# A change to a kernel

A Trainium2 kernel in raw Bass. Each change is traced through the code before it is run; then its result is given, and at the end why.

## The inputs

From the reference program:

~~~python
kernel_name = 'mk_flamingo_gated_d4_seqx_r8_96be85'
~~~

The reference program's inputs, by name, type and shape:

~~~text
x: float32 [4, 256, 256]
ctx_1024: float32 [4, 256, 128]
g_xattn: float32 [4]
g_ffn: float32 [4]
L0_xattn_Wq: float32 [128, 128]
L0_xattn_bq: float32 [128]
L0_xattn_Wk: float32 [128, 128]
L0_xattn_bk: float32 [128]
L0_ffn_gate_w: float32 [64, 256]
L0_ffn_w_gate: float32 [64, 256, 128]
L0_ffn_w_up: float32 [64, 256, 128]
L0_ffn_w_down: float32 [64, 128, 256]
L1_xattn_in_proj_w: float32 [256, 128]
L1_xattn_conv_w: float32 [256, 4]
L1_xattn_conv_b: float32 [256]
L1_xattn_x_proj_w: float32 [40, 256]
L1_xattn_dt_proj_w: float32 [256, 8]
L1_xattn_dt_proj_b: float32 [256]
L1_xattn_A_log: float32 [256, 16]
L1_xattn_D: float32 [256]
L1_ffn_A: float32 [64, 16, 256]
L1_ffn_B: float32 [64, 256, 16]
L1_ffn_W: float32 [256, 256]
L1_ffn_bias: float32 [256]
L2_xattn_Wq: float32 [256, 2048]
L2_xattn_Wk: float32 [128, 2048]
L2_xattn_Wv: float32 [128, 2048]
L2_xattn_Wo: float32 [2048, 256]
L2_xattn_gq: float32 [128]
L2_xattn_gk: float32 [128]
L2_ffn_Wr: float32 [8, 256]
L2_ffn_Wg: float32 [8, 176, 256]
L2_ffn_Wu: float32 [8, 176, 256]
L2_ffn_Wd: float32 [8, 256, 176]
L2_ffn_Wsg: float32 [352, 256]
L2_ffn_Wsu: float32 [352, 256]
L2_ffn_Wsd: float32 [256, 352]
L3_xattn_in_proj_w: float32 [256, 128]
L3_xattn_conv_w: float32 [256, 1, 4]
L3_xattn_conv_b: float32 [256]
L3_xattn_x_proj_w: float32 [40, 256]
L3_xattn_dt_proj_w: float32 [256, 8]
L3_xattn_dt_proj_b: float32 [256]
L3_xattn_A_log: float32 [256, 16]
L3_xattn_D: float32 [256]
L3_ffn_gate_w: float32 [32, 256]
L3_ffn_Wg: float32 [32, 256, 96]
L3_ffn_Wu: float32 [32, 256, 96]
L3_ffn_Wd: float32 [32, 96, 256]
L3_ffn_cWg: float32 [16, 256, 128]
L3_ffn_cWu: float32 [16, 256, 128]
L3_ffn_cWd: float32 [16, 128, 256]
~~~

## The kernel

This version passes the check below. Parts that the changes do not touch are left out, as marked.

~~~python
from contextlib import ExitStack
import concourse.bass as bass
from concourse import mybir
F32 = mybir.dt.float32
BF16 = mybir.dt.bfloat16
I32 = mybir.dt.int32
U32 = mybir.dt.uint32
ALU = mybir.AluOpType
ACT = mybir.ActivationFunctionType
AX_X = mybir.AxisListType.X
ds = bass.ds
P = 128
B, S, D = 4, 256, 256
C = 128
T = B * S
NT = T // P
HD = D // P
TPB = S // P
HALF = 512
# ... lines 20 to 22 left out
SSM_AT = 16800
ARENA = 32768
# ... lines 25 to 41 left out
def flamingo_kernel(nc, A, out):
    with ExitStack() as ctx:
        def sb(name, shape, dt=F32):
            return ctx.enter_context(nc.sbuf_tensor(name, shape, dt))
# ... lines 46 to 48 left out
        bank = [ctx.enter_context(nc.psum_tensor(f"bank{i}", [P, HALF], F32)) for i in range(8)]
# ... lines 50 to 53 left out
        ident = sb("ident", [P, P])
# ... lines 55 to 62 left out
        def area(at, *shape):
            n = 1
            for k in shape:
                n *= k
            assert at + n <= ARENA, (at, n)
            v = arena[:, at:at + n]
            if len(shape) == 2:
                v = v.rearrange("p (a b) -> p a b", a=shape[0])
            elif len(shape) == 3:
                v = v.rearrange("p (a b c) -> p a b c", a=shape[0], b=shape[1])
            return v
# ... lines 74 to 97 left out
        def prep_sp(sp):
# ... lines 99 to 105 left out
            sp.dma_start(gates[:, 0, :], A["g_xattn"].rearrange("(a n) -> a n", a=1).to_broadcast([P, LAYERS])).then_inc(s_ld_g, 16)
            sp.dma_start(gates[:, 1, :], A["g_ffn"].rearrange("(a n) -> a n", a=1).to_broadcast([P, LAYERS])).then_inc(s_ld_g, 16)
# ... lines 108 to 114 left out
        def prep_pe(pe, first, last_group):
            if first == 0:
                pe.wait_ge(s_const, 2)
            for n in range(first, last_group):
                blocks, dst = prep_groups[n]
                if n == 0:
                    pe.wait_ge(s_ld_ctx, 16)
# ... lines 122 to 128 stand in the diff
                at = 0
                for src in blocks:
                    rows = src.shape[0]
# ... lines 132 to 134 left out
        def prep_act(act, first, last_group):
            for n in range(first, last_group):
                blocks, dst = prep_groups[n]
                act.wait_ge(s_prep_t, n + 1)
                nc.scalar.copy(dst, bank[n % 2][0:dst.shape[0], 0:dst.shape[1]]).then_inc(s_prep, 1)
# ... lines 140 to 183 left out
        DI, DS, DR, DC = 256, 16, 8, 4
        HC = DI // P
        NB = 4
        GB = DS // NB
        GROUPS = B * GB * HC
        PAD = 4 + S
        bc_rows = nc.dram_tensor("bc_rows", [2, B, 2 * DS, S], F32, kind="Internal").ap()
        ssm_y = sb("ssm_y", [P, 2, B, HC, S])
        at = SSM_AT
# ... lines 193 to 202 left out
        at = ssm_tmp
# ... lines 204 to 221 left out
        s_ld_ssm = sem("s_ld_ssm")
# ... lines 223 to 240 left out
        s_ssm_sum = sem("s_ssm_sum")
# ... lines 242 to 248 stand in the diff
            ([dt_rows[:, m, c, :] for m in range(2) for c in range(HC)], dtT[:, :, :].rearrange("p a b -> p (a b)")),
        ]
        def ssm_loads_sp(sp):
            for m, name in enumerate(SSM):
# ... lines 253 to 260 left out
                    (ssm_A[:, m, :, :], A[name + "A_log"].rearrange("(c p) n -> p c n", p=P)),
# ... lines 262 to 269 stand in the diff
        def ssm_bank(i):
            return bank[4 + i]
        def ssm_in_pe(pe, m):
            if m:
                pe.wait_ge(s_ssm_y, B * HC)
                pe.wait_ge(s_f0_ye, PAIRS)
# ... lines 276 to 281 left out
        def ssm_in_act(act, m):
            if m:
                act.wait_ge(s_ssm_sum, GROUPS)
# ... lines 285 to 294 left out
        def ssm_in_dve(dve, m):
# ... lines 296 to 302 stand in the diff
            v = ssm_v[:, c, :].rearrange("p (b l) -> p b l", b=B)
# ... lines 304 to 327 left out
        def ssm_dt_act(act, m):
# ... lines 329 to 333 left out
            for c in range(HC):
                nc.scalar.activation(ssm_y[:, m, :, c, :], ssm_u[:, c, :].rearrange("p (b l) -> p b l", b=B), ACT.Copy,
                                     scale=ssm_par[:, 2, m, c:c + 1])
                for h in range(2):
                    cols = slice(h * HALF, (h + 1) * HALF)
                    act.wait_ge(s_sp_dtp, 4 * m + 2 * c + h + 1)
                    bias = ssm_par[:, 1, m, c:c + 1]
# ... lines 341 to 369 left out
        def ssm_load_sp(sp, m, b, g):
            n = m * B * GB + b * GB + g
            sp.wait_ge(s_ssm_in, HC * (n - 1))
            sp.wait_ge(s_ssm_hC, HC * (n - 1))
            if g == 0 and isinstance(b, int) and b == 0:
                sp.wait_ge(s_sp_bc, 16 * (m + 1))
                sp.wait_ge(s_sp_done, m + 1)
            for k in range(2):
                ssm_row_sp(sp, m, b, g, k)
# ... lines 379 to 395 left out
        def ssm_in_product(dve, m, b, j):
            g, c = j // HC, j % HC
            q = m * GROUPS + b * GB * HC + j
            turns = (m * B + b) * (GB // 2) + g // 2
            dve.wait_ge(s_ssm_B[g % 2], turns * 16 + 16)
            if not (isinstance(b, int) and m == 0 and b == 0 and j < 1):
                dve.wait_ge(s_ssm_h, q)
            nc.vector.tensor_tensor(ssm_in.rearrange("p (n l) -> p n l", n=NB),
                                    ssm_B[:, g % 2, :].rearrange("p (n l) -> p n l", n=NB),
                                    ssm_du[:, c, ds(b * S, S)].unsqueeze(1).to_broadcast([P, NB, S]),
                                    ALU.mult).then_inc(s_ssm_in, 1)
        def ssm_scan(dve, m, b, j):
            q = m * GROUPS + b * GB * HC + j
            dve.wait_ge(s_ssm_in, q + 1)
            dve.wait_ge(s_ssm_decay, q + 1)
            if not (isinstance(b, int) and m == 0 and b == 0 and j < 2):
                dve.wait_ge(s_ssm_hC, q - 1)
            nc.vector.tensor_tensor_scan(ssm_h[:, j % 2, :], ssm_decay[:, j % 2, :], ssm_in, 0.0,
                                         ALU.mult, ALU.add).then_inc(s_ssm_h, 1)
# ... lines 415 to 459 left out
        def ssm_out_dve(dve, m, b):
            for c in range(HC):
                dve.wait_ge(s_ssm_red, b * GB * HC + (GB - 1) * HC + c + 1)
                row = ssm_y[:, m, ds(b, 1), c, :].rearrange("p a l -> p (a l)")
                nc.vector.tensor_tensor(row, row, ssm_acc[:, c, :], ALU.add).then_inc(s_ssm_red_y, 1)
# ... lines 465 to 632 left out
        PAIRS = E0 // 2
        RING, WRING, TURN = 4, 8, 8
# ... lines 635 to 638 left out
        at = 0
# ... lines 640 to 689 left out
        s_f0_w = [sem(f"s_f0_w{r}") for r in range(WRING)]
# ... lines 691 to 716 left out
        share, spent, f0_work = sum(cost) / PAIRS, 0.0, [[] for n in range(PAIRS)]
# ... lines 718 to 916 left out
            def step(n, r, m):
                act.wait_ge(s_f0_T, n + 1)
                if n >= 2:
                    act.wait_ge(s_f0_gu, n - 1)
                nc.scalar.copy(f0_xgT[:, m, :], bank[m][:, :]).then_inc(s_f0_xgT, 1)
# ... lines 922 to 1048 left out
        l1_free = F0_W + NT * S
# ... lines 1050 to 1059 left out
        s_l1_ld = sem("s_l1_ld")
# ... lines 1061 to 1064 left out
        s_l1_mv = sem("s_l1_mv")
# ... lines 1066 to 1080 left out
        def turn_pe(pe, groups, banks, written, copied, loads={}):
            for n, (blocks, dst) in enumerate(groups):
                if n in loads:
                    (loaded, base), count = loads[n]
                    pe.wait_ge(loaded, base + count)
                if n >= 2:
                    pe.wait_ge(copied[0], copied[1] + n - 1)
                at = 0
                for src in blocks:
                    rows = src.shape[0]
                    last = nc.tensor.transpose(bank[banks[n % 2]][0:src.shape[1], at:at + rows], src, ident[0:rows, 0:rows])
                    at += rows
                last.then_inc(written[0], 1)
        def turn_act(act, groups, banks, written, copied):
            for n, (blocks, dst) in enumerate(groups):
                act.wait_ge(written[0], written[1] + n + 1)
                nc.scalar.copy(dst, bank[banks[n % 2]][0:dst.shape[0], 0:dst.shape[1]]).then_inc(copied[0], 1)
# ... lines 1098 to 1183 left out
            def add(i):
                dve.wait_ge(s_l1_out, i + 1)
                V.scalar_tensor_tensor(out=x[:, i, :], in0=bank[i % 2][:, 0:D], scalar=tanh_g[:, 1, 1:2], in1=x[:, i, :],
                                       op0=ALU.mult, op1=ALU.add).then_inc(s_l1_x, 1)
                norm_stats(dve, (i,), s_l1_x, i + 1)
# ... lines 1189 to 1210 left out
        H, HB = 16, 4
        L2_SCALE_EPS = EPS * P
        at = l1_free + 2 * AR + K1 * A1
# ... lines 1214 to 1244 left out
        s_x_wo_ld = sem("s_x_wo_ld")
        s_x_wk = [(s_f0_w[4 + r], 48 * PAIRS // WRING) for r in range(2)]
        s_x_vo = [(s_f0_w[6 + r], 48 * PAIRS // WRING) for r in range(2)]
        (s_x_K, s_x_Kc, s_x_ksq, s_x_kve, s_x_rk, s_x_khat, s_x_kt, s_x_kTc, s_x_q, s_x_qc, s_x_qsq, s_x_ss,
         s_x_qve, s_x_rq, s_x_S, s_x_top, s_x_max, s_x_exp, s_x_inv, s_x_M, s_x_Pt, s_x_PTc, s_x_O, s_x_Oc, s_x_wo,
         s_x_add) = (sem("s_x_" + n) for n in (
# ... lines 1251 to 1253 left out
        def after(eng, sem_, value):
            if not (isinstance(value, int) and value <= 0):
                if isinstance(sem_, tuple):
# ... lines 1257 to 1262 stand in the diff
            sp.dma_start(x_gqk[:, 0:1], A["L2_xattn_gq"].rearrange("(p a) -> p a", a=1)).then_inc(s_x_g, 16)
# ... lines 1264 to 1280 left out
            def head(i, k):
                h = i * HB + k
                if beyond(h + 2):
                    return
                sp.wait_ge(s_x_K, 2 * h + 2)
                load_k(h + 2, k % 2)
                sp.wait_ge(s_x_q, 2 * h + 2)
# ... lines 1288 to 1303 stand in the diff
                for p in range(2):
# ... lines 1305 to 1336 left out
            def keys_turn(g, r):
                pe.wait_ge(s_x_khat, g + 1)
                for n in range(2):
# ... lines 1340 to 1344 left out
                    for t in range(4):
                        last = nc.tensor.transpose(bank[n][:, t * P:(t + 1) * P], x_k[:, NT * r + 4 * n + t, :], ident[:, :])
                    last.then_inc(s_x_kt, 1)
            def piece(i, k, b):
# ... lines 1349 to 1354 stand in the diff
                    queries(h + 1, r, 1, turns)
                elif b == 1:
# ... lines 1357 to 1365 left out
            def scores(s, h, r, b):
                if b % 2 == 0:
                    pe.wait_ge(s_x_qc, 2 * h + b // 2 + 1)
                    pe.wait_ge(s_x_kTc, 2 * h + b // 2 + 1)
# ... lines 1370 to 1401 left out
            def step(i, k, b, ago=2):
                h = i * HB + k
                s = i * (HB * B) + (k * B + b)
                scores(s, h, k % 2, b)
                if ago >= 1:
                    turned(s - 1, (b - 1) % B)
                if ago >= 2:
                    back = b < 2
                    project_out(s - 2, h - back, (k - back) % 2, (b - 2) % B)
                piece(i, k, b)
                if ago >= 1:
                    mixed(s - 1, (b - 1) % B)
            pe.wait_ge(s_l1_mv, NT)
# ... lines 1415 to 1417 left out
# ... lines 1418 to 1433 stand in the diff
            mixed(end - 1, B - 1)
            project_out(end - 1, H - 1, (H - 1) % 2, B - 1)
        def x_act(act):
            def keys_copy(g, r, banks):
                for p in range(2):
                    act.wait_ge(s_x_K, 2 * g + p + 1)
                    after(act, s_x_kt, 2 * g - 2)
                    nc.scalar.copy(x_k[:, NT * r + 4 * p:NT * r + 4 * p + 4, :],
                                   bank[banks[p]][:, :].rearrange("p (t n) -> p t n", t=4)).then_inc(s_x_Kc, 1)
            def keys_squares(g, r, n):
                act.wait_ge(s_x_Kc, 2 * g + n + 1)
                after(act, s_x_kve, g)
                for t in range(4 * n, 4 * n + 4):
                    last = nc.scalar.activation(x_ksq[:, t, :], x_k[:, NT * r + t, :], ACT.Square,
                                                accum_out=x_kss[:, t:t + 1])
                last.then_inc(s_x_ksq, 1)
            def queries_copy(g, r, n):
                act.wait_ge(s_x_q, 2 * g + n + 1)
                after(act, s_x_S, 4 * g - (4 if n else 6))
                nc.scalar.copy(x_qT[:, r, n * HALF:(n + 1) * HALF], bank[2][:, :]).then_inc(s_x_qc, 1)
# ... lines 1454 to 1457 left out
            def wv_copy(g):
                after(act, s_x_vT, g + 1)
                after(act, s_x_M, g)
                nc.scalar.copy(x_wvT, bank[0][:, 0:P]).then_inc(s_x_vTc[0], 1)
# ... lines 1462 to 1466 left out
            def keys_turn_copy(g, r):
                if isinstance(g, int) and g == 0:
                    act.wait_ge(s_x_gqk, 1)
                for n in range(2):
                    act.wait_ge(s_x_kt, 2 * g + n + 1)
                    after(act, s_x_S, 4 * g - 4)
                    nc.scalar.activation(x_kT[:, r, n * HALF:(n + 1) * HALF], bank[n][:, :], ACT.Copy,
                                         scale=x_gqk[:, 0:1]).then_inc(s_x_kTc, 1)
            def piece(i, k, b):
# ... lines 1476 to 1481 stand in the diff
                    queries_copy(h + 1, r, 1)
                    if h >= 0 if isinstance(h, int) else True:
# ... lines 1484 to 1494 left out
            def turned_copy(s, b):
                act.wait_ge(s_x_Pt, s + 1)
                after(act, s_x_O, s - 1)
                nc.scalar.copy(x_PT[:, b % 2, :], bank[6][:, :]).then_inc(s_x_PTc, 1)
            def step(i, k, b, first=False):
# ... lines 1500 to 1504 left out
                for t in range(TPB):
                    last = nc.scalar.activation(x_P[:, b % 2, t * S:(t + 1) * S], bank[4 + b % 2][:, t * S:(t + 1) * S], ACT.Exp,
                                                bias=x_nb[:, b % 2, t:t + 1], scale=x_rq[:, k % 2, TPB * b + t:TPB * b + t + 1],
# ... lines 1508 to 1515 stand in the diff
            norm_act(act, 3)
# ... lines 1517 to 1532 stand in the diff
# ... lines 1533 to 1550 left out
            def add(s, b):
                dve.wait_ge(s_x_wo, s + 1)
                dve.wait_ge(s_x_inv, s + 1)
                after(dve, s_x_add, s)
                for t in range(TPB):
                    row = x[:, TPB * b + t, :]
                    last = V.scalar_tensor_tensor(out=row, in0=bank[3][:, t * D:(t + 1) * D], scalar=x_inv[:, b, t:t + 1], in1=row,
                                                  op0=ALU.mult, op1=ALU.add)
                last.then_inc(s_x_add, 1)
            def step(i, k, b, ago=2):
                h = i * HB + k
                s = i * (HB * B) + (k * B + b)
                par = b % 2
# ... lines 1564 to 1567 left out
                V.tensor_reduce(x_top[:, par, :], bank[4 + par][:, :].rearrange("p (t n) -> p t n", t=TPB), AX_X, ALU.max,
                                negate=True).then_inc(s_x_top, 1)
                dve.wait_ge(s_x_top, s + 1)
                for t in range(TPB):
                    last = V.tensor_scalar(x_nb[:, par, t:t + 1], x_top[:, par, t:t + 1],
                                           x_rq[:, k % 2, TPB * b + t:TPB * b + t + 1], None, ALU.mult)
# ... lines 1574 to 1605 stand in the diff
            inverse(end - 1, B - 1)
            add(end - 2, B - 2)
# ... lines 1608 to 1614 stand in the diff
# ... lines 1615 to 1625 left out
            def head(i, k, final=False):
# ... lines 1627 to 1666 stand in the diff
# ... lines 1667 to 1670 left out
        g_w = sb("g_w", [P, NT, E2])
        g_wT = ssm_y[0:E2, 0, :, :, :].rearrange(
            "p b c l -> p (b c l)")[:, 0:T]
# ... lines 1674 to 1709 stand in the diff
            while f < (e + 1) * F2:
# ... lines 1711 to 1809 stand in the diff
                last = V.max(g_best[:, i, :], g_p[:, i, :])
# ... lines 1811 to 1815 left out
            for i in range(NT):
                last = V.tensor_tensor(g_eq[:, i, :, :], iota_e[:, 0:E2].unsqueeze(1).to_broadcast([P, K2, E2]),
                                       g_idxf[:, i, 0:K2].unsqueeze(2).to_broadcast([P, K2, E2]), ALU.is_equal)
            dve_link(last)
# ... lines 1820 to 1852 stand in the diff
        TILES = T * K3 // P + E3
        assert TILES == E0 and F3S == P
        at = 0
        e_w = arena[:, at:at + E3 * HD * 2 * F3].rearrange(
            "p (e h n) -> p e h n", e=E3, h=HD); at += E3 * HD * 2 * F3
        e_cw = arena[:, at:at + E3S * HD * 2 * F3S].rearrange("p (e h n) -> p e h n", e=E3S, h=HD); at += E3S * HD * 2 * F3S
        e_wd = area(at, E3, D); at += E3 * D
        e_cwd = area(at, E3S, D); at += E3S * D
# ... lines 1861 to 1904 left out
        s_e_xg = [(s, 2 * 16 * PAIRS // RING) for s in s_f0_xg] + [(sem(f"s_e_xg{r}"), 0) for r in range(4, XR)]
        s_e_T, s_e_xgT, s_e_gu, s_e_sg, s_e_mul, s_e_Ht, s_e_d, s_e_ye = (
            (s, PAIRS) for s in (s_f0_T, s_f0_xgT, s_f0_gu, s_f0_sg, s_f0_h, s_f0_act, s_f0_d, s_f0_ye))
        s_e_hTc = (s_x_O, H * B)
        s_e_st = [(sem(f"s_e_st{r}"), 0) for r in range(4)]
# ... lines 1910 to 1925 stand in the diff
# ... lines 1926 to 2042 left out
            def step(t, k, turns):
                if k == 0:
                    read.clear()
                if not (static(t) and t + 1 >= TILES):
                    turn(t + 1, (k + 1) % XR, turns + (k + 1) // XR)
                if not (static(t) and t >= TILES):
                    gate_up(t, k % 4, k)
                if not (static(t) and not 0 <= t - 1 < TILES):
                    h_turn(t - 1, (k - 1) % 4)
                if not (static(t) and t < 2):
                    down(t - 2, (k - 2) % 4, k - 2)
# ... lines 2054 to 2088 left out
            def step(t, k, turns):
                if not (static(t) and t + 1 >= TILES):
                    xgT_copy(t + 1, (k + 1) % 4)
                if not (static(t) and t >= TILES):
                    silu(t, k % 4)
                if not (static(t) and not 0 <= t - 1 < TILES):
                    hT_copy(t - 1, (k - 1) % 4)
# ... lines 2096 to 2186 left out
            def step(t, k, turns):
                if not (static(t) and t >= TILES):
                    mult(t, k % 4)
                if not (static(t) and t < 2):
                    evict(t - 2, (k - 2) % 4, turns * (XR // 4) + (k - 2) // 4)
# ... lines 2192 to 2204 left out
        dve_link, pool_link, act_link = Link(nc.vector, s_dve), Link(nc.gpsimd, s_pool), Link(nc.scalar, s_act)
# ... lines 2206 to 2216 left out
        def _(pool):
# ... lines 2218 to 2224 left out
            l1_pool(pool)
# ... lines 2226 to 2231 stand in the diff
        def _(act):
# ... lines 2233 to 2272 left out
def kernel(**inputs):
# ... lines 2274 to 2284 left out
    for i, (shape, dtype) in enumerate(_OUTS):
        dt = _mybir.dt.from_np(_np.dtype(dtype))
        outs.append(nc.dram_tensor(f"out_{i}_dram", shape, dt, kind="ExternalOutput").ap())
# ... lines 2288 to 2290 left out
~~~

## The check

Each version is built for the chip and then run in the instruction-level simulator with its race detector on. The run must end, and the outputs must be finite and agree with the reference within bounds. A version can fail by a data race, a semaphore race, a deadlock, NaN or inf, wrong values, a read of memory that it has not written, or a refusal by the build. The simulator fills memory that was never written with NaN and refuses most reads of bytes that still belong to an earlier tile.

## Change 1, to the kernel above

~~~diff
--- before.py
+++ after.py
@@ -122,7 +122,7 @@
                 if n == 2:
                     pe.wait_ge(s_ld_w0, 16 * N_W0)
                 if n == 4:
-                    pe.wait_ge(s_ld_ssm, 16 * 16)
+                    pe.wait_ge(s_ld_ssm, 16 * 18)
                     pe.wait_ge(s_yT, NT // 2)
                 if n >= 2:
                     pe.wait_ge(s_prep, n - 1)
@@ -242,7 +242,13 @@
         s_ssm_y = sem("s_ssm_y")
         s_ssm_red = sem("s_ssm_red")
         s_ssm_red_y = sem("s_ssm_red_y")
+        g_wr = sb("g_wr", [8, D])
+        e_gw = sb("e_gw", [32, D])
+        g_wrT = sb("g_wrT", [P, HD, 8])
+        e_gwT = sb("e_gwT", [P, HD, 32])
         prep_groups += [
+            ([g_wr[:, h * P:(h + 1) * P] for h in range(HD)], g_wrT[:, :, :].rearrange("p h e -> p (h e)")),
+            ([e_gw[:, h * P:(h + 1) * P] for h in range(HD)], e_gwT[:, :, :].rearrange("p h e -> p (h e)")),
             ([win_rows[:, m, c, :] for m in range(2) for c in range(HC)], winT[:, :, :].rearrange("p a b -> p (a b)")),
             ([xp_rows[:, m, c * P:(c + 1) * P] for m in range(2) for c in range(HC)],
              xpT[:, :, :].rearrange("p a b -> p (a b)")),
@@ -262,8 +268,10 @@
                 ]
                 for dst, src in loads:
                     sp.dma_start(dst, src).then_inc(s_ld_ssm, 16)
+            sp.dma_start(g_wr[:, :], A["L2_ffn_Wr"]).then_inc(s_ld_ssm, 16)
+            sp.dma_start(e_gw[:, :], A["L3_ffn_gate_w"]).then_inc(s_ld_ssm, 16)
         def ssm_A_act(act):
-            act.wait_ge(s_ld_ssm, 16 * 16)
+            act.wait_ge(s_ld_ssm, 16 * 18)
             flat = ssm_A[:, :, :, :].rearrange("p m c n -> p (m c n)")
             act_link(nc.scalar.activation(flat, flat, ACT.Exp))
             nc.scalar.mul(flat, flat, -1.0).then_inc(s_A, 1)
@@ -296,7 +304,7 @@
             if m:
                 dve.wait_ge(s_ssm_sum, GROUPS)
             else:
-                dve.wait_ge(s_ld_ssm, 16 * 16)
+                dve.wait_ge(s_ld_ssm, 16 * 18)
             dve_link(nc.vector.memset(ssm_pad[:, :, 0:DC - 1], 0.0))
         def ssm_conv_dve(dve, m, c, taps):
             dve.wait_ge(s_sp_pad, 4 * m + 2 * c + 2)
@@ -1257,6 +1265,8 @@
                     eng.wait_ge(sem_[0], sem_[1] + value)
                 else:
                     eng.wait_ge(sem_, value)
+        def x_group(h):
+            return divmod(h, GB * HC)
         def beyond(g):
             return isinstance(g, int) and g >= H
         def x_sp(sp):
@@ -1288,16 +1298,13 @@
                 load_q(h + 2, k % 2)
                 sp.wait_ge(s_x_M, h + 1)
                 load_vo(h + 2, k % 2)
-            for k in range(HB):
-                ssm_load_sp(sp, 1, 0, k)
-                head(0, k)
-            with sp.Fori(1, H // HB - 1) as i:
-                for k in range(HB):
-                    ssm_load_sp(sp, 1, i, k)
-                    head(i, k)
-            for k in range(HB):
-                ssm_load_sp(sp, 1, B - 1, k)
-                head(H // HB - 1, k)
+            for g in range(3):
+                g_load_sp(sp, g)
+            for h in range(H):
+                if h % HC == 0:
+                    b, j = x_group(h)
+                    ssm_load_sp(sp, 1, b, j // HC)
+                head(h // HB, h % HB)
         def x_pe(pe):
             def keys(g, r, banks, turns):
                 after(pe, s_x_wk[r], turns * 16 + 16)
@@ -1349,6 +1356,8 @@
                 h = i * HB + k
                 r, turns = (k + 1) % 2, i * (HB // 2) + (k + 1) // 2
                 if beyond(h + 1):
+                    if b < 3:
+                        g_turn_pe(pe, b, (0, 1))
                     return
                 if b == 0:
                     wv_turn(h + 1, r, turns)
@@ -1418,16 +1427,9 @@
             queries(0, 0, 0, 0)
             for b in range(B):
                 piece(0, -1, b)
-            for k in range(HB):
+            for h in range(H):
                 for b in range(B):
-                    step(0, k, b, ago=k * B + b)
-            with pe.Fori(1, H // HB - 1) as i:
-                for k in range(HB):
-                    for b in range(B):
-                        step(i, k, b)
-            for k in range(HB):
-                for b in range(B):
-                    step(H // HB - 1, k, b)
+                    step(h // HB, h % HB, b, ago=min(h * B + b, 2))
             end = H * B
             turned(end - 1, B - 1)
             project_out(end - 2, H - 1, (H - 1) % 2, B - 2)
@@ -1476,6 +1478,8 @@
                 h = i * HB + k
                 r = (k + 1) % 2
                 if beyond(h + 1):
+                    if b < 3:
+                        g_turn_act(act, b, (0, 1))
                     return
                 if b == 0:
                     wv_copy(h + 1)
@@ -1508,8 +1512,8 @@
                                                 accum_out=x_sum[:, b, t:t + 1])
                 last.then_inc(s_x_exp, 1)
                 piece(i, k, b)
-                if b % 2 == 0:
-                    ssm_act(act, 1, i, 2 * k + b // 2)
+                if b == 1:
+                    ssm_act(act, 1, *x_group(i * HB + k))
             keys_copy(0, 0, (4, 5))
             keys_squares(0, 0, 0)
             keys_squares(0, 0, 1)
@@ -1517,16 +1521,9 @@
             queries_copy(0, 0, 0)
             for b in range(B):
                 piece(0, -1, b)
-            for k in range(HB):
+            for h in range(H):
                 for b in range(B):
-                    step(0, k, b, first=(k == 0 and b == 0))
-            with act.Fori(1, H // HB - 1) as i:
-                for k in range(HB):
-                    for b in range(B):
-                        step(i, k, b)
-            for k in range(HB):
-                for b in range(B):
-                    step(H // HB - 1, k, b)
+                    step(h // HB, h % HB, b, first=(h == 0 and b == 0))
             turned_copy(H * B - 1, B - 1)
         def x_dve(dve):
             V = nc.vector
@@ -1574,32 +1571,25 @@
                 last.then_inc(s_x_max, 1)
                 if ago >= 1:
                     inverse(s - 1, (b - 1) % B)
-                if par:
-                    ssm_scan(dve, 1, i, 2 * k + b // 2)
-                else:
-                    ssm_in_product(dve, 1, i, 2 * k + b // 2)
+                if b == 2:
+                    ssm_in_product(dve, 1, *x_group(h))
+                elif b == 3:
+                    ssm_scan(dve, 1, *x_group(h))
                 if ago >= 2:
                     add(s - 2, (b - 2) % B)
                 if b == 1 and not beyond(h + 1):
                     krms(h + 1)
                 if b == 2 and not beyond(h + 1):
                     qrms(h + 1)
-                if b == 1 and k == 0 and not (isinstance(i, int) and i == 0):
-                    ssm_out_dve(dve, 1, i - 1)
+                if b == 1 and h and x_group(h)[1] == 0:
+                    ssm_out_dve(dve, 1, x_group(h)[0] - 1)
                 if ago >= 1:
                     mixed_copy(s - 1, (b - 1) % B)
             krms(0)
             qrms(0)
-            for k in range(HB):
+            for h in range(H):
                 for b in range(B):
-                    step(0, k, b, ago=k * B + b)
-            with dve.Fori(1, H // HB - 1) as i:
-                for k in range(HB):
-                    for b in range(B):
-                        step(i, k, b)
-            for k in range(HB):
-                for b in range(B):
-                    step(H // HB - 1, k, b)
+                    step(h // HB, h % HB, b, ago=min(h * B + b, 2))
             end = H * B
             norm_stats(dve, range(0, TPB), s_x_add, end - 3)
             norm_stats(dve, range(TPB, 2 * TPB), s_x_add, end - 2)
@@ -1608,7 +1598,6 @@
             norm_stats(dve, range(2 * TPB, 3 * TPB), s_x_add, end - 1)
             mixed_copy(end - 1, B - 1)
             add(end - 1, B - 1)
-            ssm_out_dve(dve, 1, B - 1)
             norm_stats(dve, range(3 * TPB, 4 * TPB), s_x_add, end)
         def x_pool(pool):
             def krms(g, r):
@@ -1627,40 +1616,24 @@
                 h = i * HB + k
                 if not final:
                     krms(h + 1, (k + 1) % 2)
-                ssm_out_pool(pool, 1, i, 2 * k)
-                if not final:
                     qrms(h + 1, (k + 1) % 2)
-                ssm_out_pool(pool, 1, i, 2 * k + 1)
+                ssm_out_pool(pool, 1, *x_group(h))
             krms(0, 0)
             qrms(0, 0)
-            for k in range(HB):
-                head(0, k)
-            with pool.Fori(1, H // HB - 1) as i:
-                for k in range(HB):
-                    head(i, k)
-            for k in range(HB):
-                head(H // HB - 1, k, final=(k == HB - 1))
+            for h in range(H):
+                head(h // HB, h % HB, final=(h == H - 1))
         E2, F2, FS2, K2 = 8, 176, 352, 2
         RC = E2 * F2 // P
         g_rows = [P] * RC + [min(P, FS2 - i * P) for i in range(-(-FS2 // P))]
         GC = len(g_rows)
-        at = 0
-        g_gT = area(at, GC * D); at += GC * D
-        g_uT = area(at, GC * D); at += GC * D
-        g_dT = area(at, GC, D); at += GC * D
-        g_wbc = area(at, RC, T); at += RC * T
-        g_raw = ARENA - (2 * GC * D + HD * (E2 * F2 + FS2))
-        assert at <= g_raw and SSM_AT <= g_raw
-        g_raw_g = area(g_raw, GC, D)
-        g_raw_u = area(g_raw + GC * D, GC, D)
-        g_raw_d = area(g_raw + 2 * GC * D, HD, E2 * F2 + FS2)
-        g_sg = area(g_raw, 2, HALF)
-        g_m = area(g_raw + 2 * HALF, HALF)
-        g_hT = area(g_raw + 3 * HALF, 4, HALF)
-        g_wr = sb("g_wr", [E2, D])
-        e_gw = sb("e_gw", [32, D])
-        e_gwT = sb("e_gwT", [P, HD, 32])
-        g_wrT = sb("g_wrT", [P, HD, E2])
+        g_T = area(0, 3, 3 * D)
+        g_raw = area(l1_free, 3, 3 * D)
+        at = l1_free + 3 * 3 * D
+        g_wbc = area(at, 3, T); at += 3 * T
+        g_sg = area(at, 2, HALF); at += 2 * HALF
+        g_m = area(at, HALF); at += HALF
+        g_hT = area(at, 4, HALF); at += 4 * HALF
+        assert 3 * 3 * D <= 3 * NT * P and at <= SSM_AT
         g_p = sb("g_p", [P, NT, E2])
         g_top = sb("g_top", [P, NT])
         g_sum = sb("g_sum", [P, NT])
@@ -1674,36 +1647,22 @@
         w_rows = nc.dram_tensor("w_rows", [E2, T], F32, kind="Internal").ap()
         def wait(eng, signal, value):
             eng.wait_ge(signal[0], signal[1] + value)
-        s_g_ld = (s_l1_ld, 16 * 6)
         s_g_pt = (s_l1_pt, len(l1_groups))
         s_g_prep = (s_l1_prep, len(l1_groups))
         s_g_logit = (s_l1_vec, NT)
+        s_g_exp = (s_l1_mv, NT)
         s_g_top = (s_l1_sq, NT)
-        s_g_exp = (s_l1_mv, NT)
         s_g_w = (s_l1_v, NT)
         s_g_wt = (s_l1_Pt, NT)
         s_g_wT = (s_l1_PT, NT)
         s_g_rows = (s_x_g, 48)
-        s_g_bc = (s_x_wo_ld, 0)
-        s_g_bc0 = (s_f0_w[3], 48 * PAIRS // WRING)
-        FEW = 2
         s_g_gu = (s_l1_P, NT)
         s_g_sg = (s_x_ksq, 2 * H)
         s_g_h = (s_x_Kc, 2 * H)
         s_g_d = (s_l1_out, NT)
         s_g_x = (s_l1_x, NT)
-        s_g_ldg, s_g_ldu, s_g_ldd = ((s_f0_w[r], 48 * PAIRS // WRING) for r in range(3))
-        g_groups = [([g_wr[:, h * P:(h + 1) * P] for h in range(HD)], g_wrT[:, :, :].rearrange("p h e -> p (h e)"))]
-        g_groups.append(([e_gw[:, h * P:(h + 1) * P] for h in range(HD)], e_gwT[:, :, :].rearrange("p h e -> p (h e)")))
-        for raw, dst in ((g_raw_g, g_gT), (g_raw_u, g_uT)):
-            for c in range(0, GC, 2):
-                cols = sum(HD * g_rows[k] for k in (c, c + 1))
-                g_groups.append(([raw[0:g_rows[k], k, h * P:(h + 1) * P] for k in (c, c + 1) for h in range(HD)],
-                                 dst[:, c * D:c * D + cols]))
-        for cs in [(c, c + 1) for c in range(0, GC - 2, 2)] + [(GC - 2,), (GC - 1,)]:
-            rows = g_rows[cs[0]]
-            g_groups.append(([g_raw_d[:, jh, c * P:c * P + rows] for c in cs for jh in range(HD)],
-                             g_dT[0:rows, cs[0]:cs[-1] + 1, :].rearrange("p c n -> p (c n)")))
+        s_g_raw = [(s_f0_w[r], 48 * PAIRS // WRING) for r in range(3)]
+        s_g_bc = [(s_f0_w[3], 48 * PAIRS // WRING), (s_x_wo_ld, 0), (s_f0_w[4], 48 * PAIRS // WRING + 16 * H // 2)]
         g_spans = []
         for e in range(E2):
             f = e * F2
@@ -1711,99 +1670,179 @@
                 stop = min((f // P + 1) * P, (e + 1) * F2)
                 g_spans.append((f // P, f % P, stop - f // P * P, e))
                 f = stop
+        SH = GC - RC
+        g_order = list(range(RC, GC)) + list(range(RC))
+        g_steps = [(n, k) for n in range(2) for k in range(SH)] + [(n, k) for k in range(SH, GC) for n in range(2)]
+        STEPS = 2 * GC
+        def g_spans_of(c):
+            return [s[1:] for s in g_spans if s[0] == c]
+        def g_raw_count(k):
+            return sum(2 + max(1, len(g_spans_of(g_order[j]))) for j in range(k % 3, k + 1, 3))
+        def g_bc_count(m):
+            return sum(len(g_spans_of(j)) for j in range(m % 3, m + 1, 3))
+        def g_turn_at(k):
+            return k + 1 if k < 6 else 2 * k - 4
+        def g_load_sp(sp, k):
+            c, r = g_order[k], k % 3
+            rows, loaded = g_rows[c], s_g_raw[r][0]
+            raw = g_raw[:, r, :]
+            for w, kind in enumerate("gu"):
+                if c < RC:
+                    src = A["L2_ffn_W" + kind].rearrange("e f d -> (e f) d")[c * P:(c + 1) * P, :]
+                else:
+                    src = A["L2_ffn_Ws" + kind][(c - RC) * P:(c - RC) * P + rows, :]
+                sp.dma_start(raw[0:rows, w * D:(w + 1) * D], src).then_inc(loaded, 16)
+            raw_d = raw[:, 2 * D:3 * D].rearrange("p (h f) -> p h f", h=HD)
+            if c >= RC:
+                src = A["L2_ffn_Wsd"].rearrange("(h p) f -> p h f", p=P)[:, :, (c - RC) * P:(c - RC) * P + rows]
+                sp.dma_start(raw_d[:, :, 0:rows], src).then_inc(loaded, 16)
+            for p0, p1, e in g_spans_of(c):
+                f0 = c * P + p0 - e * F2
+                src = A["L2_ffn_Wd"].rearrange("e (h p) f -> p h e f", p=P)[:, :, e, f0:f0 + p1 - p0]
+                sp.dma_start(raw_d[:, :, p0:p1], src).then_inc(loaded, 16)
+        def g_turn_pe(pe, k, banks):
+            r, rows = k % 3, g_rows[g_order[k]]
+            wait(pe, s_g_raw[r], 16 * g_raw_count(k))
+            if k:
+                wait(pe, s_g_prep, k)
+            for j in range(4):
+                nc.tensor.transpose(bank[banks[0]][:, j * rows:(j + 1) * rows],
+                                    g_raw[0:rows, r, j * P:(j + 1) * P], ident[0:rows, 0:rows])
+            for j in range(HD):
+                last = nc.tensor.transpose(bank[banks[1]][0:rows, j * P:(j + 1) * P],
+                                           g_raw[:, r, 2 * D + j * P:2 * D + j * P + rows], ident[:, :])
+            last.then_inc(s_g_pt[0], 1)
+        def g_turn_act(act, k, banks):
+            r, rows = k % 3, g_rows[g_order[k]]
+            wait(act, s_g_pt, k + 1)
+            nc.scalar.copy(g_T[:, r, 0:4 * rows], bank[banks[0]][:, 0:4 * rows])
+            nc.scalar.copy(g_T[0:rows, r, 2 * D:3 * D], bank[banks[1]][0:rows, 0:D]).then_inc(s_g_prep[0], 1)
+        XG = H
+        g_work = [[] for t in range(STEPS)]
+        pending = [(what, q) for q in range(XG, GROUPS) for what in ("product", "scan")]
+        for t in range(1, STEPS):
+            share = 2 if t < 2 * SH else (2, 1, 1)[(t - 2 * SH) % 3]
+            g_work[t], pending = pending[:share], pending[share:]
+        assert not pending
+        g_last = max(t for t in range(STEPS) if g_work[t])
+        def g_group(q):
+            return divmod(q, GB * HC)
         def g_sp(sp):
-            sp.wait_ge(s_ssm_red_y, B * HC)
-            pad = FS2 // P * P
-            sp.dma_start(g_wr[:, :], A["L2_ffn_Wr"]).then_inc(s_g_ld[0], 16)
-            sp.dma_start(e_gw[:, :], A["L3_ffn_gate_w"]).then_inc(s_g_ld[0], 16)
-            for dst, name, shared, loaded in ((g_raw_g, "Wg", "Wsg", s_g_ldg), (g_raw_u, "Wu", "Wsu", s_g_ldu)):
-                sp.dma_start(dst[:, 0:RC, :], A["L2_ffn_" + name].rearrange("e f d -> (e f) d").rearrange(
-                    "(c p) d -> p c d", p=P)).then_inc(loaded[0], 16)
-                sp.dma_start(dst[:, RC:GC - 1, :], A["L2_ffn_" + shared][0:pad, :].rearrange("(c p) d -> p c d", p=P)
-                             ).then_inc(loaded[0], 16)
-                sp.dma_start(dst[0:FS2 - pad, GC - 1, :], A["L2_ffn_" + shared][pad:FS2, :]).then_inc(loaded[0], 16)
-            for jh in range(HD):
-                sp.dma_start(g_raw_d[:, jh, 0:E2 * F2].rearrange("p (e f) -> p e f", e=E2),
-                             A["L2_ffn_Wd"].rearrange("e (h p) f -> p h e f", p=P)[:, jh, :, :]).then_inc(s_g_ldd[0], 16)
-            sp.dma_start(g_raw_d[:, :, E2 * F2:], A["L2_ffn_Wsd"].rearrange("(h p) f -> p h f", p=P)).then_inc(s_g_ldd[0], 16)
+            for k in range(3, 6):
+                wait(sp, s_g_pt, k - 2)
+                g_load_sp(sp, k)
+            scans = [q for t in range(STEPS) for what, q in g_work[t] if what == "product" and q % HC == 0]
+            at = {q: t for t in range(STEPS) for what, q in g_work[t] if what == "product"}
+            def scan_loads(t):
+                while scans and at[scans[0]] <= t + 4:
+                    b, j = g_group(scans.pop(0))
+                    ssm_load_sp(sp, 1, b, j // HC)
+            scan_loads(0)
             wait(sp, s_g_wT, 2)
             sp.dma_start(w_rows, g_wT[:, :]).then_inc(s_g_rows[0], 16)
             wait(sp, s_g_rows, 16)
-            for c, p0, p1, e in g_spans:
-                sp.dma_start(g_wbc[p0:p1, c, :], w_rows[e:e + 1, :].to_broadcast([p1 - p0, T])
-                             ).then_inc((s_g_bc0 if c < FEW else s_g_bc)[0], 16)
-        g_steps = [(n, c) for n in range(2) for c in list(range(RC, GC)) + list(range(RC))]
+            def rows_load(m):
+                r = m % 3
+                for p0, p1, e in g_spans_of(m):
+                    sp.dma_start(g_wbc[p0:p1, r, :], w_rows[e:e + 1, :].to_broadcast([p1 - p0, T])
+                                 ).then_inc(s_g_bc[r][0], 16)
+            for m in range(3):
+                rows_load(m)
+            for t in range(SH, STEPS):
+                scan_loads(t)
+                for k in range(6, GC):
+                    if g_turn_at(k - 3) == t:
+                        wait(sp, s_g_pt, k - 2)
+                        g_load_sp(sp, k)
+                m, odd = divmod(t - 2 * SH - 2 * 3, 2)
+                if m >= 0 and not odd and m + 3 < RC:
+                    wait(sp, s_g_h, 2 * SH + 2 * m + 2)
+                    rows_load(m + 3)
+                if t == g_last + 1:
+                    e_early_sp(sp)
         def g_pe(pe):
-            turn_pe(pe, g_groups, (4, 5), s_g_pt, s_g_prep,
-                    {0: (s_g_ld, 16 * 2), 2: (s_g_ldg, 16 * 3), 2 + GC // 2: (s_g_ldu, 16 * 3), 2 + GC: (s_g_ldd, 16 * 3)})
+            wait(pe, s_g_prep, 3)
             norm_pe(pe, 5, 4)
             pe.wait_ge(s_yT, 5 * NT // 2)
-            wait(pe, s_g_prep, len(g_groups))
             for i in range(NT):
                 for h in range(HD):
                     last = nc.tensor.matmul(bank[6][:, i * E2:(i + 1) * E2], yT[:, h, i * P:(i + 1) * P], g_wrT[:, h, :],
                                             start=(h == 0), stop=(h == HD - 1))
             last.then_inc(s_g_logit[0], 1)
             def gate_up(t):
-                n, c = g_steps[t]
-                rows = g_rows[c]
+                n, k = g_steps[t]
+                rows = g_rows[g_order[k]]
+                wait(pe, s_g_prep, max(k + 1, *(j + 1 for j in range(GC) if j < SH or g_turn_at(j) <= t - 2)))
                 if t >= 2:
                     wait(pe, s_g_h, t - 1)
-                for w, wt in enumerate((g_gT, g_uT)):
+                for w in range(2):
                     for h in range(HD):
-                        last = nc.tensor.matmul(bank[2 * (t % 2) + w][0:rows, :], wt[:, c * D + h * rows:c * D + (h + 1) * rows],
+                        at = (2 * w + h) * rows
+                        last = nc.tensor.matmul(bank[2 * (t % 2) + w][0:rows, :], g_T[:, k % 3, at:at + rows],
                                                 yT[:, h, n * HALF:(n + 1) * HALF], start=(h == 0), stop=(h == HD - 1))
                 last.then_inc(s_g_gu[0], 1)
             def down(t):
-                n, c = g_steps[t]
-                rows = g_rows[c]
+                n, k = g_steps[t]
+                rows = g_rows[g_order[k]]
                 wait(pe, s_g_h, t + 1)
                 for i in range(NT // 2):
                     last = nc.tensor.matmul(bank[4 + 2 * n + i // 2][:, i % 2 * D:(i % 2 + 1) * D],
-                                            g_hT[0:rows, t % 4, i * P:(i + 1) * P], g_dT[0:rows, c, :],
-                                            start=(t % GC == 0 and i % 2 == 0), stop=(t % GC == GC - 1),
+                                            g_hT[0:rows, t % 4, i * P:(i + 1) * P], g_T[0:rows, k % 3, 2 * D:3 * D],
+                                            start=(k == 0 and i % 2 == 0), stop=(k == GC - 1),
                                             skip_group_check=True)
                 last.then_inc(s_g_d[0], 1)
             gate_up(0)
-            wait(pe, s_g_w, 1)
-            for q in range(2):
-                for i in range(4):
-                    last = nc.tensor.transpose(bank[6 + q][0:E2, i * P:(i + 1) * P], g_w[:, 4 * q + i, :], ident[:, :])
-            last.then_inc(s_g_wt[0], 1)
-            gate_up(1)
-            for t in range(2 * GC):
-                if t == GC:
+            for t in range(STEPS):
+                if t + 1 < STEPS:
+                    gate_up(t + 1)
+                for k in range(SH, GC):
+                    if g_turn_at(k) == t:
+                        wait(pe, s_g_h, t + 1)
+                        g_turn_pe(pe, k, (2 * (t % 2), 2 * (t % 2) + 1))
+                if t == SH:
                     wait(pe, s_g_wT, 2)
-                if t + 1 < 2 * GC and t:
-                    gate_up(t + 1)
                 down(t)
+                if t == SH - 1:
+                    wait(pe, s_g_w, 1)
+                    for q in range(2):
+                        for i in range(4):
+                            last = nc.tensor.transpose(bank[6 + q][0:E2, i * P:(i + 1) * P], g_w[:, 4 * q + i, :], ident[:, :])
+                    last.then_inc(s_g_wt[0], 1)
         def g_act(act):
-            act.wait_ge(s_x_add, H * B)
-            turn_act(act, g_groups, (4, 5), s_g_pt, s_g_prep)
             norm_act(act, 4)
             wait(act, s_g_top, 1)
-            for i in range(NT):
-                last = nc.scalar.activation(g_p[:, i, :], bank[6][:, i * E2:(i + 1) * E2], ACT.Exp,
-                                            bias=g_top[:, i:i + 1], accum_out=g_sum[:, i:i + 1])
-            last.then_inc(s_g_exp[0], 1)
-            for t in range(2 * GC):
-                if t == 1:
-                    wait(act, s_g_wt, 1)
-                    for q in range(2):
-                        nc.scalar.copy(g_wT[:, q * HALF:(q + 1) * HALF], bank[6 + q][0:E2, :]).then_inc(s_g_wT[0], 1)
-                rows = g_rows[g_steps[t][1]]
+            nc.scalar.activation(g_p[:, :, :], g_p[:, :, :], ACT.Exp).then_inc(s_g_exp[0], 1)
+            for t in range(STEPS):
+                rows = g_rows[g_order[g_steps[t][1]]]
                 wait(act, s_g_gu, t + 1)
                 if t >= 2:
                     wait(act, s_g_h, t - 1)
                 nc.scalar.activation(g_sg[0:rows, t % 2, :], bank[2 * (t % 2)][0:rows, :], ACT.Silu).then_inc(s_g_sg[0], 1)
+                for k in range(SH, GC):
+                    if g_turn_at(k) == t - 1:
+                        g_turn_act(act, k, (2 * ((t - 1) % 2), 2 * ((t - 1) % 2) + 1))
+                if t == SH:
+                    wait(act, s_g_wt, 1)
+                    for q in range(2):
+                        nc.scalar.copy(g_wT[:, q * HALF:(q + 1) * HALF], bank[6 + q][0:E2, :]).then_inc(s_g_wT[0], 1)
+                for what, q in (g_work[t + 1] if t + 1 < STEPS else []):
+                    if what == "product":
+                        ssm_act(act, 1, *g_group(q))
+        def g_pool(pool):
+            for q in range(XG, GROUPS):
+                ssm_out_pool(pool, 1, *g_group(q))
         def g_dve(dve):
             V = nc.vector
             dve.wait_ge(s_x_add, H * B)
             norm_dve(dve, 5)
             wait(dve, s_g_logit, 1)
-            V.tensor_reduce(g_top[:, :], bank[6][:, 0:NT * E2].rearrange("p (i e) -> p i e", i=NT), AX_X, ALU.max,
-                            negate=True).then_inc(s_g_top[0], 1)
+            logits = bank[6][:, 0:NT * E2].rearrange("p (i e) -> p i e", i=NT)
+            dve_link(V.tensor_reduce(g_top[:, :], logits, AX_X, ALU.max))
+            V.tensor_tensor(g_p[:, :, :], logits, g_top[:, :].unsqueeze(2).to_broadcast([P, NT, E2]),
+                            ALU.subtract).then_inc(s_g_top[0], 1)
+            ssm_out_dve(dve, 1, g_group(XG)[0] - 1)
             wait(dve, s_g_exp, 1)
+            dve_link(V.tensor_reduce(g_sum[:, :], g_p[:, :, :], AX_X, ALU.add))
             dve_link(V.reciprocal(g_sum[:, :], g_sum[:, :]))
             dve_link(V.tensor_tensor(g_p[:, :, :], g_p[:, :, :], g_sum[:, :].unsqueeze(2).to_broadcast([P, NT, E2]), ALU.mult))
             for i in range(NT):
@@ -1820,33 +1859,40 @@
             dve_link(V.tensor_tensor(g_w[:, :, :], g_eq[:, :, 0, :], g_eq[:, :, 1, :], ALU.add))
             V.tensor_tensor(g_w[:, :, :], g_w[:, :, :], g_p[:, :, :], ALU.mult).then_inc(s_g_w[0], 1)
             def add(n):
-                wait(dve, s_g_d, GC * (n + 1))
+                wait(dve, s_g_d, STEPS - 1 + n)
                 for i in range(2):
                     rows = x[:, 4 * n + 2 * i:4 * n + 2 * i + 2, :].rearrange("p a n -> p (a n)")
                     V.scalar_tensor_tensor(out=rows, in0=bank[4 + 2 * n + i][:, :], scalar=tanh_g[:, 1, 2:3], in1=rows,
                                            op0=ALU.mult, op1=ALU.add).then_inc(s_g_x[0], 1)
                 norm_stats(dve, range(4 * n, 4 * n + 4), s_g_x[0], s_g_x[1] + 2 * n + 2)
-            for t in range(2 * GC):
-                n, c = g_steps[t]
-                rows = g_rows[c]
+            for t in range(STEPS):
+                n, k = g_steps[t]
+                rows = g_rows[g_order[k]]
                 wait(dve, s_g_sg, t + 1)
                 if t >= 4:
                     wait(dve, s_g_d, t - 3)
                 if t:
                     wait(dve, s_g_h, t)
                 h = g_hT[0:rows, t % 4, :]
-                if c >= RC:
+                if k < SH:
                     V.tensor_tensor(h, g_sg[0:rows, t % 2, :], bank[2 * (t % 2) + 1][0:rows, :], ALU.mult).then_inc(s_g_h[0], 1)
                 else:
-                    few = len([s for s in g_spans if s[0] < FEW])
-                    if t == GC - RC:
-                        wait(dve, s_g_bc0, 16 * few)
-                    if t == GC - RC + FEW:
-                        wait(dve, s_g_bc, 16 * (len(g_spans) - few))
+                    m = k - SH
+                    if n == 0:
+                        wait(dve, s_g_bc[m % 3], 16 * g_bc_count(m))
                     dve_link(V.tensor_tensor(g_m, g_sg[:, t % 2, :], bank[2 * (t % 2) + 1][:, :], ALU.mult))
-                    V.tensor_tensor(h, g_m, g_wbc[:, c, n * HALF:(n + 1) * HALF], ALU.mult).then_inc(s_g_h[0], 1)
-                if t == GC:
-                    add(0)
+                    V.tensor_tensor(h, g_m, g_wbc[:, m % 3, n * HALF:(n + 1) * HALF], ALU.mult).then_inc(s_g_h[0], 1)
+                for what, q in g_work[t]:
+                    if what == "product":
+                        ssm_in_product(dve, 1, *g_group(q))
+                    else:
+                        ssm_scan(dve, 1, *g_group(q))
+                    b, j = g_group(q)
+                    if what == "scan" and j == HC - 1 and b > g_group(XG)[0]:
+                        ssm_out_dve(dve, 1, b - 1)
+                if t == g_last + 2:
+                    ssm_out_dve(dve, 1, B - 1)
+            add(0)
             add(1)
         E3, F3, K3, GROUP3 = 32, 96, 4, 2
         E3S, F3S, SMALL = E3 // GROUP3, 128, 0.05
@@ -1910,16 +1956,22 @@
         s_e_ld = (s_x_w[0], 16 * H // 2)
         s_e_more = [(s, 16 * SUMS) for s in s_f0_more]
         s_e_x = (s_f0_x, B)
-        EL = 10
+        EL = 14
+        E_EARLY = -(-(SSM_AT - E3 * HD * 2 * F3) // (HD * 2 * F3S))
+        def e_load_sp(sp, dst, n, name, first, last):
+            for w, kind in enumerate("gu"):
+                src = A["L3_ffn_" + name + kind].rearrange("e (h p) i -> p h e i", p=P)
+                for h in range(HD):
+                    sp.dma_start(dst[:, first:last, h, w * n:(w + 1) * n], src[:, h, first:last, :]).then_inc(s_e_ld[0], 16)
+        def e_early_sp(sp):
+            sp.wait_ge(s_ssm_red_y, B * HC)
+            sp.dma_start(e_wd[0:F3, :, :], A["L3_ffn_Wd"].rearrange("e i n -> i e n")).then_inc(s_e_ld[0], 16)
+            sp.dma_start(e_cwd, A["L3_ffn_cWd"].rearrange("e i n -> i e n")).then_inc(s_e_ld[0], 16)
+            e_load_sp(sp, e_cw, F3S, "cW", E_EARLY, E3S)
         def e_sp(sp):
             wait(sp, s_g_x, 4)
-            for dst, n, name in ((e_w, F3, "W"), (e_cw, F3S, "cW")):
-                for w, kind in enumerate("gu"):
-                    src = A["L3_ffn_" + name + kind].rearrange("e (h p) i -> p h e i", p=P)
-                    for h in range(HD):
-                        sp.dma_start(dst[:, :, h, w * n:(w + 1) * n], src[:, h, :, :]).then_inc(s_e_ld[0], 16)
-            sp.dma_start(e_wd[0:F3, :, :], A["L3_ffn_Wd"].rearrange("e i n -> i e n")).then_inc(s_e_ld[0], 16)
-            sp.dma_start(e_cwd, A["L3_ffn_cWd"].rearrange("e i n -> i e n")).then_inc(s_e_ld[0], 16)
+            e_load_sp(sp, e_w, F3, "W", 0, E3)
+            e_load_sp(sp, e_cw, F3S, "cW", 0, E_EARLY)
             sp.wait_ge(s_z_x, 2 * B)
             sp.dma_start(e_sums[0][0:T, :].rearrange("(i p) d -> p i d", p=P), x[:, :, :]).then_inc(s_e_init[0], 16)
             sp.wait_ge(s_y, 8 * NT)
@@ -2226,6 +2278,7 @@
             norm_pool(pool, 4)
             x_pool(pool)
             norm_pool(pool, 5)
+            g_pool(pool)
             norm_pool(pool, 6)
             e_pool(pool)
         @block.scalar
~~~

### Trace

1. Hunks in order.
- prep_pe, ssm_A_act, ssm_in_dve: `s_ld_ssm` waits go from 16 to 18 DMAs.
- Two prep groups are added: `g_wr`/`e_gw` into `g_wrT`/`e_gwT`, loaded in ssm_loads_sp.
- x stage: Fori loops are unrolled, one ssm group per head (`x_group`), `g_load_sp` 0..2 at the start, and `g_turn_pe/act` in the last head on banks 0,1.
- g stage layout: rings of three, `g_T` at 0, `g_raw`, `g_wbc`, `g_sg`, `g_m`, `g_hT` from `l1_free`.
- Signals: `s_g_raw` and `s_g_bc` are lists over `s_f0_w` and `s_x_wo_ld`.
- g_sp, g_pe, g_act, g_dve are rewritten and g_pool is new; 16 ssm groups move into g.
- e loads: split into `e_early_sp` and `e_sp`, with `EL = 14`.

2. Load counts. ssm_loads_sp issued 16 DMAs, and the two new ones make 18, matching every changed wait. For the e loads, early issues wd, cwd and 4 for cW, which is 6; `e_sp` issues 4 + 4 = 8; the sum is 14 = EL. `E_EARLY` = ceil((16800-12288)/512) = 9, so early cW begins at 12288+4608 = 16896, past `SSM_AT`, and `e_cwd` ends at 32768 = ARENA. Both counts agree.

3. Prep groups. `g_wr[:, h*P:(h+1)*P]` is [8,128], giving [128,8] outputs at columns 0 and 8; `e_gwT` needs 64 columns. Adding two groups keeps bank parity. The callers of prep_pe are left out, so their group limits are not visible.

4. Last head turn. Could `g_turn_pe(pe, 0, (0,1))` meet an ACT read of bank 1? At h=15, b=0, `scores` waits `s_x_kTc` for 31, which covers the copy from bank 0. The copy from bank 1 is number 32, waited for at b=2. Whether `turned(59)` orders it depends on the left-out piece lines that place keys_turn_copy, so this stays open. The Trainium skill's PSUM page does count same-bank PE write with ACT read as a collision, so it matters only if no such order exists.

5. Constants of the g stage. RC = 8*176/128 = 11, GC = 14, SH = 3, STEPS = 28. `g_steps` 0..5 are k=0..2 for n=0 then n=1; afterwards k sits at steps 2k and 2k+1. `g_turn_at`: k=3→4, 4→5, 5→6, 6→8, 7→10, 8→12, 13→22.

6. Slot reuse in `g_T`. Turn k=3 (slot 0) comes in PE iteration 4, after down(3), the last user of k=0. Turn k=8 comes at 12, while k=5 ends at step 11. ACT's copy waits `s_g_pt`, raised by a later transpose, and the Trainium skill's TensorE page states that matmuls complete in program order. Banks: gate_up(t) waits for every turn with `g_turn_at(j) <= t - 2`, so the copy out of those banks is done. This closes.

7. ssm work. 32 items: t=1..5 take 10, t=6..20 take 20, t=21 takes 2, so `g_last` = 21 and `assert not pending` holds. DVE finishes the last ssm_out at t=23, while SP meets `e_early_sp` at t=22. After that SP still owes rows 9 (t=24) and rows 10 (t=26), first needed at DVE steps 24 and 26, after 23. No cycle there.

8. SP loop against the row loads. Question: does SP issue each `rows_load` before waiting on something that needs it? Rows 0..2 are issued before the loop and serve steps 6..11. Chunk m=3 (k=6, n=0) is DVE step 12, which runs `wait(dve, s_g_bc[m % 3], 16 * g_bc_count(m))`. Spans of chunk 0 are 1 and of chunk 3 (384..512) are 1, so 32 above base is needed on `s_f0_w[3]`, and rows 0 supplied 16.

9. SP trips by hand.
- t=4: k=6, `wait(sp, s_g_pt, 4)`, turn 3 in PE iteration 4. Passes.
- t=8: k=9, pt 7, turn 6 at PE iteration 8, which needs `s_g_h` 9, step 8 (m=1). Rows present.
- t=10: k=10, pt 8, turn 7 at PE iteration 10, needing h 11, step 10 (m=2). Rows present.
- t=12: the k loop comes first. `g_turn_at(8)` = 12, so k=11 does `wait(sp, s_g_pt, k - 2)`, pt 9. Only afterwards does `m, odd = divmod(12 - 6 - 6, 2)` = (0, 0) reach `rows_load(3)`.

10. Who raises pt 9? Turns 0..2 come from the x stage and 3..7 by PE iteration 10, which makes 8. The ninth is turn 8, in PE iteration 12, preceded by `wait(pe, s_g_h, t + 1)` = 13. Thirteen increments above base require DVE steps 0..12. Step 12's `s_g_h` increment follows its `s_g_bc[0]` wait, for the row load that SP has not issued.

11. Could an escape exist? `rows_load` is called only for 0..2 before the loop and in this block, and no earlier t gives m+3 = 3, since t=11 yields m=-1. `s_f0_w[3]` gets no other printed increment in this stage, and its base is the earlier total. SP executes waits in its own order. So SP waits for PE, PE for DVE, and DVE for SP: a cycle on every schedule.

12. Remaining places. `s_g_raw` counts: a shared chunk issues 2+1 DMAs, as `max(1, ...)` says; a routed chunk issues 2 plus its spans. `rows_load` overwrites wait for h 2m+8, after steps 2m+6 and 2m+7. `wait(sp, s_g_h, 2*SH + 2*m + 2)` at m=0 asks 8, already met when SP is stuck. The g_w transposes into banks 6,7 precede down(3), held by `wait(pe, s_g_wT, 2)`.

13. Weighing. The bank 1 question of step 4 rests on unseen lines and is only possible. The cycle of steps 9 to 11 is certain from printed lines. The forecast is that the run will stop in the g stage with SP at pt 9, PE at `s_g_h` 13 and DVE at the row-weight wait of step 12.

Verdict before the run: it deadlocks (chance of passing: 3 in 100).

### Result

The version failed with a data race.

~~~text
PsumBankConflict: PSUM bank conflict (core 0): PE WRITE(bank1) and the earlier Activation READ(bank1) both use PSUM bank 1, partitions 0-31, and nothing orders them: the earlier instruction is Activation instruction #1008 and engine PE is only synchronized with Activation instructions through #1007.
Prior Instruction I-4268 : ACT Activation wait:S[s_x_S]>=56 out=[dt.float32@arena_set+10624:[[32768, 128], [1, 512]]] in=[dt.float32@bank1_set:[[512, 128], [1, 512]], 0, dt.float32@x_gqk_set:[[2, 128], [1, 1]], 0] func=ActivationFunctionType.Copy  update:S[s_x_kTc]++1
Current Instruction I-11408 :  PE Matmult out=[dt.float32@bank1_set:[[512, 128], [1, 128]]] in=[dt.float32@ident_set:[[128, 128], [1, 128]], dt.float32@arena_set+4096:[[32768, 128], [1, 128]]] start_tensor_calc=True stop_tensor_calc=True is_transpose=True tile_size=(128, 128) tile_position=(0, 0) 
~~~

## Trying a fix

Step 4's open question: ACT's read with `s_x_S` >= 56 raises `s_x_kTc` to 32; `g_turn_pe` writes bank 1 when 31 is covered. PE needs 32 first. Steps 8 to 11 hold too: row loads must precede SP's `s_g_pt` and scan-load waits.

~~~diff
--- before.py
+++ after.py
@@ -1358,4 +1358,5 @@
                 if beyond(h + 1):
                     if b < 3:
+                        pe.wait_ge(s_x_kTc, 2 * H)
                         g_turn_pe(pe, b, (0, 1))
                     return
@@ -1750,4 +1751,8 @@
                 rows_load(m)
             for t in range(SH, STEPS):
+                m, odd = divmod(t - 2 * SH - 2 * 3, 2)
+                if m >= 0 and not odd and m + 3 < RC:
+                    wait(sp, s_g_h, 2 * SH + 2 * m + 2)
+                    rows_load(m + 3)
                 scan_loads(t)
                 for k in range(6, GC):
@@ -1755,8 +1760,4 @@
                         wait(sp, s_g_pt, k - 2)
                         g_load_sp(sp, k)
-                m, odd = divmod(t - 2 * SH - 2 * 3, 2)
-                if m >= 0 and not odd and m + 3 < RC:
-                    wait(sp, s_g_h, 2 * SH + 2 * m + 2)
-                    rows_load(m + 3)
                 if t == g_last + 1:
                     e_early_sp(sp)
~~~

Copy 32 needs only PE turns of head 14 and `s_x_S` 56, so the new wait ends. At t=12 the row load asks `s_g_h` 8, before `scan_loads` asks for the product of group 25, itself in DVE step 12, and before pt 9. Later row loads keep that order, and `e_early_sp` still follows rows 8. Left-out waits and arena areas used by the new g stage remain the risk; both known faults are closed. Chance of passing: 73 in 100.

The patched version passed the check.

The run bears out both hunks together, though neither was tested alone and no chip ran the patched version. The patch cures the race; the waits repeated at b = 1 and 2 add nothing. The cause's "Steps 8 to 11 hold too" is false: `scan_loads(12)` stops SP before the pt 9 wait. "must precede" holds only for waits that need the DVE step using those rows, which is step 12 for `rows_load(3)`. "needs only PE turns" rests partly on left-out lines.

## Why change 1 failed

The deciding rule is in the message and in the Trainium skill's PSUM page: accesses of two engines to one bank and quadrant must be ordered, because the hardware does not arbitrate. Before change 1 this branch only returned, so nothing wrote the bank there. A chip could be harmed: an overlap raises `PSUM_COLLISION`, and colliding reads mostly return wrong data. No chip run is shown.

A second fault follows from the printed lines, though no run showed it. An engine executes its waits in order, so SP must issue a row load before any wait that needs the DVE step using those rows. At t = 12 `scan_loads(t)` comes first. It loads q = 28, n = 30, and `ssm_load_sp` waits `s_ssm_in` at 58, which needs product 25. DVE issues that product in step 12, after its wait for the rows of `rows_load(3)`. SP and DVE would wait for each other.

The trace in hindsight. Step 4 found the pair and the counts 31 and 32, then left it open; step 13 ranked it "only possible". It was assumed that `turned(59)` might order the copy. In ACT's `step` the exp's `then_inc(s_x_exp, 1)` precedes `piece(i, k, b)`, so an exp count for step 59 would not cover a copy in that step's piece. The x stage comes before the g stage, so step 13's forecast of a stop in the g stage was false.

Step 8's count is right, and a deadlock at DVE step 12's row wait does follow from the printed lines, but the failing run stopped before it. Step 9's "The k loop comes first" is false: `scan_loads(t)` does. SP sticks there, waiting for DVE directly, so step 11's path through PE and step 13's "SP at pt 9" are false too.

The patched version lacks this cycle. SP's wait of t = 10 for pt 8 already needs `s_g_h` 11, so at t = 12 the row load's wait for 8 is met, and `rows_load(3)` goes out before `scan_loads(12)` and the pt 9 wait.

To carry over. When a new PE write reuses a PSUM bank that another engine copies out, compute the semaphore count of the last copy of that bank and check that PE has waited for that count or is ordered after the copy through other waits. A wait one lower may cover only the neighbouring bank.
